# A change to a kernel

A Trainium2 kernel in raw Bass. Each change is traced through the code before it is run; then its result is given, and at the end why.

## The inputs

The reference program's inputs, by name, type and shape:

~~~text
x: float32 [8, 256, 512]
cond_2048: float32 [8, 512]
L0_cond_coupling: float32 [512, 512]
L0_cond_bias: float32 [512]
L0_ffn_gate_up_packed: int32 [2816, 64]
L0_ffn_gate_up_scales: float16 [4, 2816]
L0_ffn_down_packed: int32 [512, 176]
L0_ffn_down_scales: float16 [11, 512]
~~~

## The kernel

This version passes the check below. Parts that the changes do not touch are left out, as marked.

~~~python
from contextlib import ExitStack
import numpy as np
import concourse.bass as bass
from concourse import mybir
F32 = mybir.dt.float32
F16 = mybir.dt.float16
I32 = mybir.dt.int32
ALU = mybir.AluOpType
ACT = mybir.ActivationFunctionType
AX = mybir.AxisListType
B, T, N = 8, 256, 512
I = 1408
P = 128
KT = N // P
HC = KT // 2
HB = HC * B
STEPS = 16
BLOCKS = T // STEPS
STAGES = 4 * STEPS
HS = STEPS // 2
TOK = STEPS * B
UNITS = I // P
UW = 2 * KT * P + N
COPIES = 2
DT, EPSILON, ALPHA, BETA, CLAMP = 0.01, 0.08, 0.7, 0.8, 20.0
S = 65536.0
CH = DT / 2
AH = CH * EPSILON
COEF = [CH, 2 * CH, CH / 3]
STAGE_COEF = [0, 0, 1, 2]
def linear_parts():
    r, p, q1, q2, q3, q4, one = np.eye(7)
    a, b = AH, BETA
    p2 = p + a * (q1 + ALPHA * one - b * p)
    p3 = p + a * (q2 + ALPHA * one - b * p2)
    p4 = p + 2 * a * (q3 + ALPHA * one - b * p3)
    p_next = (-p + p2 + 2 * p3 + p4 + a * (q4 + ALPHA * one - b * p4)) / 3
    return np.stack([q1 + CH * (r - p), q1 + CH * (r - p2), q1 + 2 * CH * (r - p3),
                     (-q1 + q2 + 2 * q3 + q4 + CH * (r - p4)) / 3, p_next])
LINEAR = linear_parts()
ROWS = len(LINEAR)
SUM_R_PARTS = (ROWS - 1) * KT
BY_R, BY_P, BY_Q1, BY_Q2, BY_Q3, BY_Q4, BY_ONE = range(7)
CUBE = [-COEF[STAGE_COEF[i]] / (3 * S * S) for i in range(4)]
SHIFT = [(COEF[STAGE_COEF[i]] + LINEAR[i, BY_Q1 + i]) / CUBE[i] for i in range(4)]
W_SCALE = 64.0
H_SCALE = 2.0 ** -9
Y_SCALE = W_SCALE * H_SCALE
UNPACK_BUFS = 3
FP4_BITS = 2.0 ** 14
EPS = 1e-6
FFN_FIRST = 2
GU_PARTS = 4
DOWN_PARTS = 4
DOWN_LAG = 5
START_LATE = 4
CATCH_UP = 6
def ffn_schedule(late, catch_up):
    gate_ups = [(u, j) for u in range(UNITS) for j in range(2 * GU_PARTS * KT)]
    downs = [(u, j) for u in range(UNITS) for j in range(2 * DOWN_PARTS)]
    down_cost = N // 2 // P
    even = (len(gate_ups) + down_cost * (len(downs) - 2 * DOWN_PARTS)) / STAGES
    at, done, budget, s = {}, {}, 0.0, FFN_FIRST
    while gate_ups or downs:
# ... lines 65 to 80 left out
    def __init__(self, late, catch_up):
        self.pe, gate_up = ffn_schedule(late, catch_up)
        self.silu = {s + 1: u for u, s in gate_up.items()}
        self.h32 = {s + 2: u for u, s in gate_up.items()}
        self.hh = {s + 3: u for u, s in gate_up.items()}
        self.hl = {s + 4: u for u, s in gate_up.items()}
        self.norm_sum = max(self.pe) + 1
        self.norm_root = self.norm_sum + 1
        busy = set(self.h32) | set(self.hl) | {s + STAGES for s in (*self.h32, *self.hl)}
        free = [s for s in range(self.norm_sum + 3, 2 * STAGES) if s not in busy]
        self.norm_out = {s: n for n, s in enumerate(free[:KT])}
        self.end = max(self.norm_out) + 1
    def rest(self):
        return [{s: x for s, x in part.items() if s >= STAGES} for part in
                (self.pe, self.silu, self.h32, self.hh, self.hl)] + [self.norm_sum]
SCHEDULE = Schedule(0, 0)
FIRST_SCHEDULE = Schedule(START_LATE, CATCH_UP)
assert FIRST_SCHEDULE.rest() == SCHEDULE.rest()
assert UNITS % 2 == 1
class Signals:
    def __init__(self, new, tag, parity):
        self.parity = parity
        made = []
        def sem(name):
            made.append(new(f"{name}_{tag}"))
            return made[-1]
        self.q_ready = sem("q_ready")
        self.tanh_hi = sem("tanh_hi")
        self.tanh_32 = sem("tanh_32")
        self.tanh_lo = sem("tanh_lo")
        self.products = sem("products")
        self.squared = sem("squared")
        self.cubed = sem("cubed")
        self.local_in = sem("local_in")
        self.clipped = sem("clipped")
        self.linear0 = sem("linear0")
        self.pool_local = sem("pool_local")
        self.pool_link = sem("pool_link")
        self.p_ready = sem("p_ready")
        self.sum_r_ready = sem("sum_r_ready")
        self.drive_lo = sem("drive_lo")
        self.drive_hi = sem("drive_hi")
        self.xh_ready = sem("xh_ready")
        self.xl_ready = sem("xl_ready")
        self.gu_ready = sem("gu_ready")
        self.silu_ready = sem("silu_ready")
# ... lines 127 to 129 left out
        self.down_done = sem("down_done")
        self.sumsq_ready = sem("sumsq_ready")
        self.rinv_ready = sem("rinv_ready")
        self.out_ready = sem("out_ready")
        self.xres_in = sem("xres_in")
# ... lines 135 to 137 left out
def program(nc, x, drive, cond_t, coupling_t, bias_t, packed, scales, out):
    ctx = ExitStack()
    def sb(name, shape, dt=F32):
        return ctx.enter_context(nc.sbuf_tensor(name, shape, dt))
    def sem(name):
        return ctx.enter_context(nc.semaphore(name))
    with ctx:
        coup = sb("coup", [P, KT, N])
        wscan = sb("wscan", [P, 3, 2, KT, N], F16)
        hist = sb("hist", [P, KT, STEPS, B])
        q_raw = sb("q_raw", [P, KT, B])
        q_stage = [sb(f"q_stage{i}", [P, KT, B]) for i in (2, 3, 4)]
        p_state = sb("p_state", [P, KT, B])
        p_term = sb("p_term", [P, KT, B])
        p_sum = sb("p_sum", [P, KT, B])
        th = [sb(f"th{i}", [P, KT, 2, B], F16) for i in range(2)]
        t32 = sb("t32", [P, KT, B])
        q_sq = sb("q_sq", [P, KT, B])
        q_cub = sb("q_cub", [P, KT, B])
        by = {n: sb(f"by_{n}", [P, ROWS, KT, B]) for n in ("p", "q1", "q2", "q3")}
        constant = sb("constant", [P, ROWS, KT])
        term = sb("term", [P, ROWS, KT, B])
        sum_r = sb("sum_r", [P, STEPS, ROWS, KT, B])
        linear0 = sb("linear0", [P, KT, B])
        sum_p = sb("sum_p", [P, ROWS, KT, B])
        sum_q1 = sb("sum_q1", [P, ROWS, KT, B])
        sum_q2 = sb("sum_q2", [P, ROWS, KT, B])
        sum_q3 = sb("sum_q3", [P, ROWS, KT, B])
        bias = sb("bias", [P, KT])
        dr = sb("dr", [P, STEPS, KT, B])
        wffn = sb("wffn", [P, UNITS, 2, UW], F16)
        raw = [sb(f"raw{i}", [P, UW], I32) for i in range(UNPACK_BUFS)]
# ... lines 170 to 186 left out
        APART = 256
        scan_ps = ctx.enter_context(nc.psum_tensor("scan_ps", [P, 6 * APART], F32))
        gu_ps = [ctx.enter_context(nc.psum_tensor(f"gu_ps{i}", [P, 512], F32)) for i in range(2)]
        y_ps = [ctx.enter_context(nc.psum_tensor(f"y_ps{i}", [P, N], F32)) for i in range(2)]
        wide_prod, three = [], []
        for half in range(2):
# ... lines 193 to 196 left out
        local_ps = scan_ps[:, 2 * APART:4 * APART].rearrange("p (h r) -> p h r", h=2)[:, :, 0:HB]
        def halves(tile):
            return tile.rearrange("p (h c) b -> p h (c b)", h=2)
        scan_in = sem("scan_in")
# ... lines 201 to 213 left out
        def wait_unit(engine, name, f, g, u):
            if u >= 2:
                engine.wait_ge(name(f), u - 1)
            elif g:
                engine.wait_ge(name(g), UNITS - 1 + u)
        def gate_up(pe, f, g, u, j):
# ... lines 220 to 226 left out
            if u == 0 and half == 0 and which == 0:
                pe.wait_ge(f.xl_ready, kt + 1)
            i = nc.tensor.matmul(gu_ps[b][:, half * P:(half + 1) * P], wffn[:, u, part, col:col + P],
                                 tokens[f.parity][:, kt, :], start=(r == 0), stop=(r == GU_PARTS * KT - 1))
            if j == 2 * GU_PARTS * KT - 1:
                i.then_inc(f.gu_ready, 1)
        def down(pe, f, u, j):
            b = (u + f.parity) % 2
            if j == 0:
                pe.wait_ge(f.hl_ready, u + 1)
            which, half = divmod(j, 2)
            part, h = ((0, hh), (0, hl), (1, hh), (1, hl))[which]
            cols = slice(half * N // 2, (half + 1) * N // 2)
            i = nc.tensor.matmul(y_ps[f.parity][:, cols], h[b][:, :], wffn[:, u, part, 2 * KT * P:][:, cols],
                                 start=(u == 0 and j == 0), stop=(u == UNITS - 1 and which == DOWN_PARTS - 1),
                                 skip_group_check=True)
            if j == 2 * DOWN_PARTS - 1:
                i.then_inc(f.down_done, 1)
        def ffn_silu(act, f, g, u):
            b = (u + f.parity) % 2
            act.wait_ge(f.gu_ready, u + 1)
            wait_unit(act, lambda s: s.h32_ready, f, g, u)
            nc.scalar.activation(silu[b][:, :], gu_ps[b][:, 0:P], ACT.Silu,
                                 scale=1.0 / W_SCALE).then_inc(f.silu_ready, 1)
        def ffn_h32(dve, f, g, u):
            b = (u + f.parity) % 2
            dve.wait_ge(f.silu_ready, u + 1)
            wait_unit(dve, lambda s: s.hl_ready, f, g, u)
            nc.vector.scalar_tensor_tensor(h32[b][:, :], gu_ps[b][:, P:2 * P], H_SCALE / W_SCALE,
                                           silu[b][:, :], ALU.mult, ALU.mult).then_inc(f.h32_ready, 1)
        def ffn_hh(act, f, g, u):
            b = (u + f.parity) % 2
            act.wait_ge(f.h32_ready, u + 1)
            wait_unit(act, lambda s: s.down_done, f, g, u)
            nc.scalar.activation(hh[b][:, :], h32[b][:, :], ACT.Copy).then_inc(f.hh_ready, 1)
        def ffn_hl(dve, f, u):
            b = (u + f.parity) % 2
            dve.wait_ge(f.hh_ready, u + 1)
            nc.vector.tensor_tensor(hl[b][:, :], h32[b][:, :], hh[b][:, :], ALU.subtract).then_inc(f.hl_ready, 1)
        def hist_high(act, f, c):
            nc.scalar.activation(xh[f.parity][:, c, :], hist[:, c].rearrange("p t b -> p (t b)"), ACT.Copy,
                                 scale=1.0 / S).then_inc(f.xh_ready, 1)
        def hist_low(dve, f, c):
            dve.wait_ge(f.xh_ready, c + 1)
            nc.vector.scalar_tensor_tensor(xl[f.parity][:, c, :], hist[:, c].rearrange("p t b -> p (t b)"), 1.0 / S,
                                           xh[f.parity][:, c, :], ALU.mult, ALU.subtract).then_inc(f.xl_ready, 1)
        def norm_sum(act, f):
            act.wait_ge(f.down_done, UNITS)
            nc.scalar.activation(junk[:, :], y_ps[f.parity][:, :], ACT.Square,
                                 accum_out=sumsq[:, 0:1]).then_inc(f.sumsq_ready, 1)
        def norm_root(pool, f):
            pool.wait_ge(f.sumsq_ready, 1)
            nc.gpsimd.tensor_scalar(meansq[:, :], sumsq[:, :], 1.0 / N, EPS * Y_SCALE * Y_SCALE,
                                    ALU.mult, ALU.add).then_inc(f.rinv_ready, 1)
            pool.wait_ge(f.rinv_ready, 1)
            nc.gpsimd.tensor_tensor(rinv[:, :], meansq[:, :], mhalf[:, :], ALU.pow).then_inc(f.rinv_ready, 1)
        def norm_out(dve, f, n):
            if n == 0:
                dve.wait_ge(f.rinv_ready, 2)
                dve.wait_ge(f.xres_in, 16)
                dve.wait_ge(f.osb_free, 1)
            c = slice(n * P, (n + 1) * P)
            nc.vector.scalar_tensor_tensor(osb[:, c], y_ps[f.parity][:, c], rinv[:, 0:1], xres[:, c],
                                           ALU.mult, ALU.add).then_inc(f.out_ready, 1)
        def act_ffn(act, plan, f, g, s):
            if s in plan.silu:
                ffn_silu(act, f, g, plan.silu[s])
            if s in plan.hh:
                ffn_hh(act, f, g, plan.hh[s])
            if s == plan.norm_sum:
                norm_sum(act, f)
        def dve_ffn(dve, plan, f, g, s):
            if s in plan.h32:
                ffn_h32(dve, f, g, plan.h32[s])
            if s in plan.hl:
                ffn_hl(dve, f, plan.hl[s])
            if s in plan.norm_out:
                norm_out(dve, f, plan.norm_out[s])
        def pe_ffn(pe, plan, f, g, s):
            for kind, u, j in plan.pe.get(s, []):
                if kind == "gate_up":
                    gate_up(pe, f, g, u, j)
                else:
                    down(pe, f, u, j)
        def sum_drive(n, half, done):
            row, c = divmod(n, KT)
            steps = slice(half * HS, (half + 1) * HS)
            nc.scalar.activation(sum_r[:, steps, row, c, :], dr[:, steps, c, :], ACT.Identity,
                                 bias=constant[:, row, c:c + 1],
                                 scale=float(LINEAR[row, BY_R] * S)).then_inc(done, 1)
        def sp_store(sp, f, k):
            sp.wait_ge(f.out_ready, KT)
            sp.dma_start(x_rows(out, k), osb[:, :]).then_inc(stored, 16)
            sp.wait_ge(stored, 16)
            sp.sem_inc(stored, -16)
        def sp_residual(sp, f, k):
            sp.sem_inc(f.osb_free, 1)
            sp.dma_start(xres[:, :], x_rows(x, k)).then_inc(f.xres_in, 16)
        def x_rows(ap, k):
            return ap.rearrange("b (k t) n -> k t b n", t=STEPS)[k]
        with nc.Block() as block:
            @block.sync
            def _(sp):
                def load_unit(u):
                    b = u % UNPACK_BUFS
                    if u >= UNPACK_BUFS:
                        sp.wait_ge(dq_w32, u - UNPACK_BUFS + 1)
                    words = packed[u].unsqueeze(1)
                    sp.dma_start(raw[b][:, :], words.to_broadcast([P // 8, 8, UW])).then_inc(raw_in[b], 16)
                    sp.dma_start(sc[b][:, :], scales[u:u + 1, :].to_broadcast([P, UW])).then_inc(raw_in[b], 16)
                sp.dma_start(q_raw[:, :, :], cond_t).then_inc(scan_in, 16)
                sp.dma_start(bias[:, :], bias_t).then_inc(scan_in, 16)
                load_unit(0)
                for half in range(2):
                    sp.dma_start(dr[:, half * HS:(half + 1) * HS], drive[half]).then_inc(loaded, 16)
                load_unit(1)
                load_unit(2)
                sp.dma_start(coup[:, :, :], coupling_t).then_inc(coup_in, 16)
                for u in range(3, UNITS):
                    load_unit(u)
                sp.wait_ge(loaded, 32)
            @block.gpsimd
            def _(pool):
                nc.gpsimd.iota(shift[:, :], [[0, 1]], base=P - 1, channel_multiplier=-1).then_inc(iota_done, 1)
                for name, column in (("p", BY_P), ("q1", BY_Q1), ("q2", BY_Q2), ("q3", BY_Q3)):
                    for row in range(1, ROWS):
                        nc.gpsimd.memset(by[name][:, row], float(LINEAR[row, column]))
                nc.gpsimd.memset(mhalf[:, :], -0.5)
                for u in range(UNITS):
                    pool.wait_ge(dq_hi, u + 1)
                    nc.gpsimd.tensor_tensor(wffn[:, u, 1, :], w32[u % UNPACK_BUFS][:, :], wffn[:, u, 0, :],
                                            ALU.subtract).then_inc(dq_lo, 1)
            @block.scalar
            def _(act):
                nc.scalar.preload_act_table(ACT.Silu)
                act.wait_ge(loaded, 32)
                act.wait_ge(constants, ROWS)
                for n in range(SUM_R_PARTS):
                    sum_drive(n, 0, sums_set)
                for u in range(UNITS):
                    act.wait_ge(dq_w32, u + 1)
                    nc.scalar.activation(wffn[:, u, 0, :], w32[u % UNPACK_BUFS][:, :], ACT.Copy).then_inc(dq_hi, 1)
                    if u == 1:
                        act.wait_ge(coup_in, 16)
                        for n, coef in enumerate(COEF):
                            nc.scalar.activation(wscan[:, n, 0], coup[:, :, :], ACT.Copy,
                                                 scale=coef * S).then_inc(coup_hi, 1)
            @block.vector
            def _(dve):
                count = [0]
                def link(ins):
                    count[0] += 1
                    ins.then_inc(setup_link, 1)
                    dve.wait_ge(setup_link, count[0])
                dve.wait_ge(scan_in, 32)
                nc.vector.tensor_scalar(p_state[:, :, :], q_raw[:, :, :], S, None, ALU.mult)
                nc.vector.tensor_scalar(hist[:, :, STEPS - 1, :], q_raw[:, :, :], S, None, ALU.mult)
                for row in range(ROWS):
                    nc.vector.tensor_scalar(constant[:, row], bias[:, :], float(LINEAR[row, BY_R] * S),
                                            float(LINEAR[row, BY_ONE] * S), ALU.mult, ALU.add).then_inc(constants, 1)
                dve.wait_ge(constants, ROWS)
                for c in range(KT):
                    wide = constant[:, ROWS - 1, c:c + 1].unsqueeze(2).to_broadcast([P, STEPS, B])
                    nc.vector.tensor_copy(sum_r[:, :, ROWS - 1, c, :], wide)
                dve.wait_ge(iota_done, 1)
                link(nc.vector.tensor_scalar(shift[:, :], shift[:, :], 7, 2, ALU.bitwise_and,
                                             ALU.logical_shift_left))
                link(nc.vector.tensor_copy(q_raw[:, :, :], hist[:, :, STEPS - 1, :]))
                def unpack(u):
                    b = u % UNPACK_BUFS
                    bits = nib[u % 2]
                    dve.wait_ge(raw_in[b], 32 * (u // UNPACK_BUFS + 1))
                    link(nc.vector.tensor_scalar(bits[:, :], raw[b][:, :], shift[:, 0:1], -(1 << 28),
                                                 ALU.logical_shift_left, ALU.bitwise_and))
                    link(nc.vector.tensor_scalar(bits[:, :], bits[:, :], 3, 0x8E000000 - (1 << 32),
                                                 ALU.arith_shift_right, ALU.bitwise_and))
                    fp4 = bits[:, :].bitcast(F16).rearrange("p (n two) -> p n two", two=2)[:, :, 1]
                    if u >= UNPACK_BUFS:
                        dve.wait_ge(dq_lo, u - UNPACK_BUFS + 1)
                    nc.vector.scalar_tensor_tensor(w32[b][:, :], fp4, FP4_BITS * W_SCALE, sc[b][:, :],
                                                   ALU.mult, ALU.mult).then_inc(dq_w32, 1)
                for u in range(UNPACK_BUFS + 1):
                    unpack(u)
                dve.wait_ge(sums_set, SUM_R_PARTS)
                nc.vector.scalar_tensor_tensor(linear0[:, :, :], p_state[:, :, :], float(LINEAR[0, BY_P]),
                                               sum_r[:, 0, 0], ALU.mult, ALU.add)
                for n, coef in enumerate(COEF):
                    dve.wait_ge(coup_hi, n + 1)
                    nc.vector.scalar_tensor_tensor(wscan[:, n, 1], coup[:, :, :], coef * S, wscan[:, n, 0],
                                                   ALU.mult, ALU.subtract)
                for u in range(UNPACK_BUFS + 1, UNITS):
                    unpack(u)
        def jobs(now, before, ffn, rest, s):
            here = []
            if rest and STAGES + s < SCHEDULE.end:
                here.append((SCHEDULE, before, now, STAGES + s))
            if ffn:
                here.append((SCHEDULE, now, before, s) if rest else (FIRST_SCHEDULE, now, None, s))
            return here
        def sp_block(sp, k, now, before, ffn, rest):
            if before:
                sp.wait_ge(before.sum_r_ready, 2 * SUM_R_PARTS)
            sp.dma_start(dr[:, 0:HS], drive[2 * k + 2]).then_inc(now.drive_lo, 16)
            if rest:
                sp_store(sp, before, k - 2)
            if ffn:
                sp_residual(sp, now, k - 1)
            sp.wait_ge(now.sum_r_ready, SUM_R_PARTS)
            sp.dma_start(dr[:, HS:STEPS], drive[2 * k + 3]).then_inc(now.drive_hi, 16)
        def pe_block(pe, now, before, ffn, rest):
            def couple(s, part, k_half, n_half, tanh_parts=2):
# ... lines 438 to 450 left out
            for s in range(STAGES):
                pe.wait_ge(now.tanh_hi, 2 * s + 1)
                couple(s, 1, 0, 0, 1)
                if s:
                    pe.wait_ge(now.q_ready, 2 * s)
                elif before:
                    pe.wait_ge(before.q_ready, 2 * STAGES)
                couple(s, 1, 0, 1, 1)
                pe.wait_ge(now.tanh_hi, 2 * s + 2)
                couple(s, 1, 1, 0, 1)
                pe.wait_ge(now.tanh_lo, 2 * s + 1)
                couple(s, 0, 0, 0)
                couple(s, 0, 0, 1)
                pe.wait_ge(now.tanh_lo, 2 * s + 2)
                couple(s, 0, 1, 0).then_inc(now.products, 1)
                couple(s, 1, 1, 1)
# ... lines 467 to 469 left out
        def act_block(act, now, before, ffn, rest):
            for s in range(STAGES):
                q = q_raw if s % 4 == 0 else q_stage[s % 4 - 1]
                for half in range(2):
                    c = slice(half * HC, (half + 1) * HC)
                    if s:
                        act.wait_ge(now.q_ready, 2 * s - 1 + half)
                    elif before:
                        act.wait_ge(before.q_ready, 2 * STAGES - 1 + half)
                    nc.scalar.activation(th[s % 2][:, c, 0, :], q[:, c, :], ACT.Tanh,
                                         scale=1.0 / S).then_inc(now.tanh_hi, 1)
                    nc.scalar.activation(t32[:, c, :], q[:, c, :], ACT.Tanh,
                                         scale=1.0 / S).then_inc(now.tanh_32, 1)
                if ffn and s in (1, 2):
                    act.wait_ge(before.clipped, STEPS)
                    for c in range((s - 1) * HC, s * HC):
                        hist_high(act, now, c)
                if s == 1 and before:
                    act.wait_ge(before.drive_hi, 16)
                if s == 2 * SUM_R_PARTS:
                    act.wait_ge(now.drive_lo, 16)
                if s < 2 * SUM_R_PARTS and s % 2 == 1:
                    sum_drive(s // 2, 1, now.sum_r_ready)
                if s >= 2 * SUM_R_PARTS and s % 2 == 0:
                    sum_drive(s // 2 - SUM_R_PARTS, 0, now.sum_r_ready)
                for job in jobs(now, before, ffn, rest, s):
                    act_ffn(act, *job)
        def dve_block(dve, now, before, ffn, rest):
            linear = [linear0[:, :, :], sum_q1[:, 1], sum_q2[:, 2], sum_q3[:, 3]]
            for s in range(STAGES):
                t, i = divmod(s, 4)
                q = hist[:, :, (t - 1) % STEPS, :] if i == 0 else q_stage[i - 1][:, :, :]
                q_next = q_raw if i == 3 else q_stage[i]
                def square():
                    if i:
                        dve.wait_ge(now.q_ready, 2 * s)
                    elif t:
                        dve.wait_ge(now.clipped, t)
                    elif before:
                        dve.wait_ge(before.clipped, STEPS)
                    nc.vector.tensor_tensor(q_sq[:, :, :], q, q, ALU.mult).then_inc(now.squared, 1)
                def cube():
                    dve.wait_ge(now.squared, s + 1)
                    nc.vector.scalar_tensor_tensor(q_cub[:, :, :], q_sq[:, :, :], SHIFT[i], q,
                                                   ALU.add, ALU.mult).then_inc(now.cubed, 1)
                def low_part(half):
                    c = slice(half * HC, (half + 1) * HC)
                    dve.wait_ge(now.tanh_32, 2 * s + 1 + half)
                    nc.vector.tensor_tensor(th[s % 2][:, c, 1, :], t32[:, c, :], th[s % 2][:, c, 0, :],
                                            ALU.subtract).then_inc(now.tanh_lo, 1)
                if i:
                    square()
                    low_part(0)
                    cube()
                    low_part(1)
                else:
                    low_part(0)
                    square()
                    low_part(1)
                    cube()
                dve.wait_ge(now.cubed, s + 1)
                if i:
                    dve.wait_ge(now.pool_local, 3 * t + i)
                elif t:
                    dve.wait_ge(now.linear0, t)
                elif before:
                    dve.wait_ge(before.linear0, STEPS)
                nc.vector.scalar_tensor_tensor(local_ps, halves(q_cub[:, :, :]), CUBE[i], halves(linear[i]),
                                               ALU.mult, ALU.add).then_inc(now.local_in, 1)
                for job in jobs(now, before, ffn, rest, s):
                    dve_ffn(dve, *job)
                if ffn and s in (1, 2):
                    for c in range((s - 1) * HC, s * HC):
                        hist_low(dve, now, c)
                for half in range(2):
                    if half == 0 and i == 0:
                        dve.wait_ge(now.local_in, s + 1)
                    dve.wait_ge(now.products, 2 * s + 1 + half)
                    if half == 0 and i:
                        dve.wait_ge(now.local_in, s + 1)
                    nc.vector.tensor_reduce(q_next[:, half * HC:(half + 1) * HC, :], three[half], AX.X,
                                            ALU.add).then_inc(now.q_ready, 1)
                if i == 3:
                    dve.wait_ge(now.p_ready, t + 1)
                    if t + 1 == HS:
                        dve.wait_ge(now.sum_r_ready, SUM_R_PARTS)
                    if t + 1 == STEPS:
                        dve.wait_ge(now.sum_r_ready, 2 * SUM_R_PARTS)
                    nc.vector.scalar_tensor_tensor(linear0[:, :, :], p_state[:, :, :], float(LINEAR[0, BY_P]),
                                                   sum_r[:, (t + 1) % STEPS, 0], ALU.mult,
                                                   ALU.add).then_inc(now.linear0, 1)
                    dve.wait_ge(now.q_ready, 2 * s + 2)
                    if ffn and t == 0:
                        dve.wait_ge(now.xl_ready, KT)
                    nc.vector.tensor_scalar(hist[:, :, t, :], q_raw[:, :, :], -CLAMP * S, CLAMP * S,
                                            ALU.max, ALU.min).then_inc(now.clipped, 1)
        def pool_block(pool, now, before, ffn, rest):
            links, locals_done = [0], [0]
            def link(ins):
                links[0] += 1
                ins.then_inc(now.pool_link, 1)
                pool.wait_ge(now.pool_link, links[0])
            def to_dve(ins):
                locals_done[0] += 1
                ins.then_inc(now.pool_local, 1)
                pool.wait_ge(now.pool_local, locals_done[0])
            def add_times(to, x, name, base, first, signal):
                rows = slice(first, ROWS)
                wide = x.unsqueeze(1).to_broadcast([P, ROWS - first, KT, B])
                link(nc.gpsimd.tensor_tensor(term[:, rows], wide, by[name][:, rows], ALU.mult))
                signal(nc.gpsimd.tensor_tensor(to[:, rows], term[:, rows], base[:, rows], ALU.add))
            def ffn_part(s):
                for plan, f, _, at in jobs(now, before, ffn, rest, s):
                    if at == plan.norm_root:
                        norm_root(pool, f)
            for t in range(STEPS):
                if t == 0 and before:
                    pool.wait_ge(before.sum_r_ready, 2 * SUM_R_PARTS)
                if t == HS:
                    pool.wait_ge(now.sum_r_ready, SUM_R_PARTS)
                add_times(sum_p, p_state[:, :, :], "p", sum_r[:, t], 1, link)
                ffn_part(4 * t)
                if t:
                    pool.wait_ge(now.clipped, t)
                elif before:
                    pool.wait_ge(before.clipped, STEPS)
                add_times(sum_q1, hist[:, :, (t - 1) % STEPS, :], "q1", sum_p, 1, to_dve)
                ffn_part(4 * t + 1)
                pool.wait_ge(now.q_ready, 8 * t + 2)
                add_times(sum_q2, q_stage[0][:, :, :], "q2", sum_q1, 2, to_dve)
                ffn_part(4 * t + 2)
                pool.wait_ge(now.q_ready, 8 * t + 4)
                add_times(sum_q3, q_stage[1][:, :, :], "q3", sum_q2, 3, to_dve)
                ffn_part(4 * t + 3)
                pool.wait_ge(now.q_ready, 8 * t + 6)
                link(nc.gpsimd.tensor_scalar(p_term[:, :, :], q_stage[2][:, :, :], float(LINEAR[4, BY_Q4]), None,
                                             ALU.mult))
                link(nc.gpsimd.tensor_tensor(p_sum[:, :, :], p_term[:, :, :], sum_q3[:, 4], ALU.add))
                nc.gpsimd.tensor_scalar(p_state[:, :, :], p_sum[:, :, :], -CLAMP * S, CLAMP * S,
                                        ALU.max, ALU.min).then_inc(now.p_ready, 1)
                pool.wait_ge(now.p_ready, t + 1)
                if t == HS and before:
                    pool.wait_ge(now.xres_in, 16)
                    pool.wait_ge(now.down_done, 2)
                    pool.wait_ge(now.drive_lo, 16)
                    if rest:
                        pool.wait_ge(before.out_ready, KT)
                    nc.gpsimd.sem_clear(before.range)
        def sp_tail(sp, now, before):
            sp_store(sp, before, BLOCKS - 2)
            sp_residual(sp, now, BLOCKS - 1)
            sp_store(sp, now, BLOCKS - 1)
            sp.wait_ge(before.drive_hi, 16)
        def pe_tail(pe, now, before):
            for s in range(STAGES, SCHEDULE.end):
                pe_ffn(pe, SCHEDULE, before, now, s)
            for s in range(SCHEDULE.end):
                pe_ffn(pe, SCHEDULE, now, before, s)
        def act_tail(act, now, before):
            act.wait_ge(before.clipped, STEPS)
            for c in range(KT):
                hist_high(act, now, c)
            for s in range(STAGES, SCHEDULE.end):
                act_ffn(act, SCHEDULE, before, now, s)
            for s in range(SCHEDULE.end):
                act_ffn(act, SCHEDULE, now, before, s)
        def dve_tail(dve, now, before):
            for c in range(KT):
                hist_low(dve, now, c)
            for s in range(STAGES, SCHEDULE.end):
                dve_ffn(dve, SCHEDULE, before, now, s)
            for s in range(SCHEDULE.end):
                dve_ffn(dve, SCHEDULE, now, before, s)
        def pool_tail(pool, now, before):
            norm_root(pool, before)
            norm_root(pool, now)
# ... lines 646 to 648 left out
            def _(sp):
                sp_block(sp, 0, even, None, ffn=False, rest=False)
                sp_block(sp, 1, odd, even, ffn=True, rest=False)
                with sp.Fori(1, BLOCKS // 2) as pair:
                    sp_block(sp, 2 * pair, even, odd, ffn=True, rest=True)
                    sp_block(sp, 2 * pair + 1, odd, even, ffn=True, rest=True)
                sp_tail(sp, even, odd)
            @block.tensor
            def _(pe):
                pe_block(pe, even, None, ffn=False, rest=False)
                pe_block(pe, odd, even, ffn=True, rest=False)
                with pe.Fori(1, BLOCKS // 2):
                    pe_block(pe, even, odd, ffn=True, rest=True)
                    pe_block(pe, odd, even, ffn=True, rest=True)
                pe_tail(pe, even, odd)
            @block.scalar
            def _(act):
                act_block(act, even, None, ffn=False, rest=False)
                act_block(act, odd, even, ffn=True, rest=False)
                with act.Fori(1, BLOCKS // 2):
                    act_block(act, even, odd, ffn=True, rest=True)
                    act_block(act, odd, even, ffn=True, rest=True)
                act_tail(act, even, odd)
            @block.vector
            def _(dve):
                dve_block(dve, even, None, ffn=False, rest=False)
                dve_block(dve, odd, even, ffn=True, rest=False)
                with dve.Fori(1, BLOCKS // 2):
                    dve_block(dve, even, odd, ffn=True, rest=True)
                    dve_block(dve, odd, even, ffn=True, rest=True)
                dve_tail(dve, even, odd)
            @block.gpsimd
            def _(pool):
                pool_block(pool, even, None, ffn=False, rest=False)
                pool_block(pool, odd, even, ffn=True, rest=False)
                with pool.Fori(1, BLOCKS // 2):
                    pool_block(pool, even, odd, ffn=True, rest=True)
                    pool_block(pool, odd, even, ffn=True, rest=True)
                pool_tail(pool, even, odd)
def kernel(x, cond_2048, L0_cond_coupling, L0_cond_bias, L0_ffn_gate_up_packed, L0_ffn_gate_up_scales,
# ... lines 689 to 710 left out
    args = [nc.dram_tensor(name, a.shape, mybir.dt.from_np(a.dtype), kind="ExternalInput").ap()
            for name, a in arrays.items()]
    out = nc.dram_tensor("out", (B, T, N), F32, kind="ExternalOutput").ap()
# ... lines 714 to 717 left out
~~~

## The check

Each version is built for the chip and then run in the instruction-level simulator with its race detector on. The run must end, and the outputs must be finite and agree with the reference within bounds. A version can fail by a data race, a semaphore race, a deadlock, NaN or inf, wrong values, a read of memory that it has not written, or a refusal by the build. The simulator fills memory that was never written with NaN and refuses most reads of bytes that still belong to an earlier tile.

## Change 1, to the kernel above

~~~diff
--- before.py
+++ after.py
@@ -37,10 +37,22 @@
     p_next = (-p + p2 + 2 * p3 + p4 + a * (q4 + ALPHA * one - b * p4)) / 3
     return np.stack([q1 + CH * (r - p), q1 + CH * (r - p2), q1 + 2 * CH * (r - p3),
                      (-q1 + q2 + 2 * q3 + q4 + CH * (r - p4)) / 3, p_next])
-LINEAR = linear_parts()
-ROWS = len(LINEAR)
-SUM_R_PARTS = (ROWS - 1) * KT
 BY_R, BY_P, BY_Q1, BY_Q2, BY_Q3, BY_Q4, BY_ONE = range(7)
+P_SHIFT = ALPHA / BETA
+def shifted_parts():
+    linear = linear_parts()
+    linear[:, BY_ONE] += linear[:, BY_P] * P_SHIFT
+    linear[-1, BY_ONE] -= P_SHIFT
+    assert abs(linear[-1, BY_ONE]) < 1e-12 and linear[-1, BY_R] == 0
+    return linear
+LINEAR = shifted_parts()
+ROWS = len(LINEAR) - 1
+SUM_R_PARTS = ROWS * KT
+BY_OWN = [float(x) for x in LINEAR[-1]]
+P_UNIT = BY_OWN[BY_Q4]
+P_ROW = [float(LINEAR[i, BY_P] * P_UNIT) for i in range(ROWS)]
+P_SUM = [BY_OWN[BY_P] * P_UNIT / BY_OWN[BY_Q1], BY_OWN[BY_Q1] / BY_OWN[BY_Q2],
+         BY_OWN[BY_Q2] / BY_OWN[BY_Q3], BY_OWN[BY_Q3] / BY_OWN[BY_Q4]]
 CUBE = [-COEF[STAGE_COEF[i]] / (3 * S * S) for i in range(4)]
 SHIFT = [(COEF[STAGE_COEF[i]] + LINEAR[i, BY_Q1 + i]) / CUBE[i] for i in range(4)]
 W_SCALE = 64.0
@@ -49,6 +61,7 @@
 UNPACK_BUFS = 3
 FP4_BITS = 2.0 ** 14
 EPS = 1e-6
+LOCALS = STEPS * 27
 FFN_FIRST = 2
 GU_PARTS = 4
 DOWN_PARTS = 4
@@ -109,14 +122,9 @@
         self.tanh_32 = sem("tanh_32")
         self.tanh_lo = sem("tanh_lo")
         self.products = sem("products")
-        self.squared = sem("squared")
-        self.cubed = sem("cubed")
-        self.local_in = sem("local_in")
+        self.local = sem("local")
         self.clipped = sem("clipped")
-        self.linear0 = sem("linear0")
-        self.pool_local = sem("pool_local")
-        self.pool_link = sem("pool_link")
-        self.p_ready = sem("p_ready")
+        self.other_cleared = sem("other_cleared")
         self.sum_r_ready = sem("sum_r_ready")
         self.drive_lo = sem("drive_lo")
         self.drive_hi = sem("drive_hi")
@@ -148,21 +156,17 @@
         q_raw = sb("q_raw", [P, KT, B])
         q_stage = [sb(f"q_stage{i}", [P, KT, B]) for i in (2, 3, 4)]
         p_state = sb("p_state", [P, KT, B])
-        p_term = sb("p_term", [P, KT, B])
-        p_sum = sb("p_sum", [P, KT, B])
+        p_part = [sb(f"p_part{i}", [P, KT, B]) for i in range(4)]
         th = [sb(f"th{i}", [P, KT, 2, B], F16) for i in range(2)]
         t32 = sb("t32", [P, KT, B])
         q_sq = sb("q_sq", [P, KT, B])
         q_cub = sb("q_cub", [P, KT, B])
-        by = {n: sb(f"by_{n}", [P, ROWS, KT, B]) for n in ("p", "q1", "q2", "q3")}
         constant = sb("constant", [P, ROWS, KT])
-        term = sb("term", [P, ROWS, KT, B])
         sum_r = sb("sum_r", [P, STEPS, ROWS, KT, B])
-        linear0 = sb("linear0", [P, KT, B])
-        sum_p = sb("sum_p", [P, ROWS, KT, B])
-        sum_q1 = sb("sum_q1", [P, ROWS, KT, B])
-        sum_q2 = sb("sum_q2", [P, ROWS, KT, B])
-        sum_q3 = sb("sum_q3", [P, ROWS, KT, B])
+        with_p = [sb(f"with_p{i}", [P, KT, B]) for i in range(ROWS)]
+        with_q1 = [sb(f"with_q1_{i}", [P, KT, B]) for i in (1, 2, 3)]
+        with_q2 = [sb(f"with_q2_{i}", [P, KT, B]) for i in (2, 3)]
+        with_q3 = sb("with_q3", [P, KT, B])
         bias = sb("bias", [P, KT])
         dr = sb("dr", [P, STEPS, KT, B])
         wffn = sb("wffn", [P, UNITS, 2, UW], F16)
@@ -348,9 +352,6 @@
             @block.gpsimd
             def _(pool):
                 nc.gpsimd.iota(shift[:, :], [[0, 1]], base=P - 1, channel_multiplier=-1).then_inc(iota_done, 1)
-                for name, column in (("p", BY_P), ("q1", BY_Q1), ("q2", BY_Q2), ("q3", BY_Q3)):
-                    for row in range(1, ROWS):
-                        nc.gpsimd.memset(by[name][:, row], float(LINEAR[row, column]))
                 nc.gpsimd.memset(mhalf[:, :], -0.5)
                 for u in range(UNITS):
                     pool.wait_ge(dq_hi, u + 1)
@@ -379,15 +380,12 @@
                     ins.then_inc(setup_link, 1)
                     dve.wait_ge(setup_link, count[0])
                 dve.wait_ge(scan_in, 32)
-                nc.vector.tensor_scalar(p_state[:, :, :], q_raw[:, :, :], S, None, ALU.mult)
+                nc.vector.tensor_scalar(p_state[:, :, :], q_raw[:, :, :], -P_SHIFT, S / P_UNIT, ALU.add, ALU.mult)
                 nc.vector.tensor_scalar(hist[:, :, STEPS - 1, :], q_raw[:, :, :], S, None, ALU.mult)
                 for row in range(ROWS):
                     nc.vector.tensor_scalar(constant[:, row], bias[:, :], float(LINEAR[row, BY_R] * S),
                                             float(LINEAR[row, BY_ONE] * S), ALU.mult, ALU.add).then_inc(constants, 1)
                 dve.wait_ge(constants, ROWS)
-                for c in range(KT):
-                    wide = constant[:, ROWS - 1, c:c + 1].unsqueeze(2).to_broadcast([P, STEPS, B])
-                    nc.vector.tensor_copy(sum_r[:, :, ROWS - 1, c, :], wide)
                 dve.wait_ge(iota_done, 1)
                 link(nc.vector.tensor_scalar(shift[:, :], shift[:, :], 7, 2, ALU.bitwise_and,
                                              ALU.logical_shift_left))
@@ -408,8 +406,9 @@
                 for u in range(UNPACK_BUFS + 1):
                     unpack(u)
                 dve.wait_ge(sums_set, SUM_R_PARTS)
-                nc.vector.scalar_tensor_tensor(linear0[:, :, :], p_state[:, :, :], float(LINEAR[0, BY_P]),
-                                               sum_r[:, 0, 0], ALU.mult, ALU.add)
+                for row in (0, 1):
+                    nc.vector.scalar_tensor_tensor(with_p[row][:, :, :], p_state[:, :, :], P_ROW[row],
+                                                   sum_r[:, 0, row], ALU.mult, ALU.add)
                 for n, coef in enumerate(COEF):
                     dve.wait_ge(coup_hi, n + 1)
                     nc.vector.scalar_tensor_tensor(wscan[:, n, 1], coup[:, :, :], coef * S, wscan[:, n, 0],
@@ -495,126 +494,142 @@
                 for job in jobs(now, before, ffn, rest, s):
                     act_ffn(act, *job)
         def dve_block(dve, now, before, ffn, rest):
-            linear = [linear0[:, :, :], sum_q1[:, 1], sum_q2[:, 2], sum_q3[:, 3]]
-            for s in range(STAGES):
-                t, i = divmod(s, 4)
-                q = hist[:, :, (t - 1) % STEPS, :] if i == 0 else q_stage[i - 1][:, :, :]
+            linear = [with_p[0], with_q1[0], with_q2[0], with_q3]
+            count = [0]
+            def local(ins):
+                count[0] += 1
+                ins.then_inc(now.local, 1)
+                return count[0]
+            def add(to, x, factor, base):
+                return local(nc.vector.scalar_tensor_tensor(to, x, factor, base, ALU.mult, ALU.add))
+            def low_part(s, half):
+                c = slice(half * HC, (half + 1) * HC)
+                dve.wait_ge(now.tanh_32, 2 * s + 1 + half)
+                nc.vector.tensor_tensor(th[s % 2][:, c, 1, :], t32[:, c, :], th[s % 2][:, c, 0, :],
+                                        ALU.subtract).then_inc(now.tanh_lo, 1)
+            def square(q):
+                return local(nc.vector.tensor_tensor(q_sq[:, :, :], q, q, ALU.mult))
+            def cube(i, q):
+                return local(nc.vector.scalar_tensor_tensor(q_cub[:, :, :], q_sq[:, :, :], SHIFT[i], q,
+                                                            ALU.add, ALU.mult))
+            def cube_in(i):
+                return local(nc.vector.scalar_tensor_tensor(local_ps, halves(q_cub[:, :, :]), CUBE[i],
+                                                            halves(linear[i][:, :, :]), ALU.mult, ALU.add))
+            def add_p(row, step):
+                return add(with_p[row][:, :, :], p_state[:, :, :], P_ROW[row], sum_r[:, step % STEPS, row])
+            def finish(s):
+                i = s % 4
                 q_next = q_raw if i == 3 else q_stage[i]
-                def square():
-                    if i:
-                        dve.wait_ge(now.q_ready, 2 * s)
-                    elif t:
-                        dve.wait_ge(now.clipped, t)
-                    elif before:
-                        dve.wait_ge(before.clipped, STEPS)
-                    nc.vector.tensor_tensor(q_sq[:, :, :], q, q, ALU.mult).then_inc(now.squared, 1)
-                def cube():
-                    dve.wait_ge(now.squared, s + 1)
-                    nc.vector.scalar_tensor_tensor(q_cub[:, :, :], q_sq[:, :, :], SHIFT[i], q,
-                                                   ALU.add, ALU.mult).then_inc(now.cubed, 1)
-                def low_part(half):
-                    c = slice(half * HC, (half + 1) * HC)
-                    dve.wait_ge(now.tanh_32, 2 * s + 1 + half)
-                    nc.vector.tensor_tensor(th[s % 2][:, c, 1, :], t32[:, c, :], th[s % 2][:, c, 0, :],
-                                            ALU.subtract).then_inc(now.tanh_lo, 1)
-                if i:
-                    square()
-                    low_part(0)
-                    cube()
-                    low_part(1)
-                else:
-                    low_part(0)
-                    square()
-                    low_part(1)
-                    cube()
-                dve.wait_ge(now.cubed, s + 1)
-                if i:
-                    dve.wait_ge(now.pool_local, 3 * t + i)
-                elif t:
-                    dve.wait_ge(now.linear0, t)
-                elif before:
-                    dve.wait_ge(before.linear0, STEPS)
-                nc.vector.scalar_tensor_tensor(local_ps, halves(q_cub[:, :, :]), CUBE[i], halves(linear[i]),
-                                               ALU.mult, ALU.add).then_inc(now.local_in, 1)
                 for job in jobs(now, before, ffn, rest, s):
                     dve_ffn(dve, *job)
                 if ffn and s in (1, 2):
                     for c in range((s - 1) * HC, s * HC):
                         hist_low(dve, now, c)
+                dve.wait_ge(now.local, in_psum)
                 for half in range(2):
-                    if half == 0 and i == 0:
-                        dve.wait_ge(now.local_in, s + 1)
                     dve.wait_ge(now.products, 2 * s + 1 + half)
-                    if half == 0 and i:
-                        dve.wait_ge(now.local_in, s + 1)
                     nc.vector.tensor_reduce(q_next[:, half * HC:(half + 1) * HC, :], three[half], AX.X,
                                             ALU.add).then_inc(now.q_ready, 1)
-                if i == 3:
-                    dve.wait_ge(now.p_ready, t + 1)
-                    if t + 1 == HS:
-                        dve.wait_ge(now.sum_r_ready, SUM_R_PARTS)
-                    if t + 1 == STEPS:
-                        dve.wait_ge(now.sum_r_ready, 2 * SUM_R_PARTS)
-                    nc.vector.scalar_tensor_tensor(linear0[:, :, :], p_state[:, :, :], float(LINEAR[0, BY_P]),
-                                                   sum_r[:, (t + 1) % STEPS, 0], ALU.mult,
-                                                   ALU.add).then_inc(now.linear0, 1)
-                    dve.wait_ge(now.q_ready, 2 * s + 2)
-                    if ffn and t == 0:
-                        dve.wait_ge(now.xl_ready, KT)
-                    nc.vector.tensor_scalar(hist[:, :, t, :], q_raw[:, :, :], -CLAMP * S, CLAMP * S,
-                                            ALU.max, ALU.min).then_inc(now.clipped, 1)
+            for t in range(STEPS):
+                q1 = hist[:, :, (t - 1) % STEPS, :]
+                q2, q3, q4 = (x[:, :, :] for x in q_stage)
+                s = 4 * t
+                if t == 0 and before:
+                    dve.wait_ge(before.local, LOCALS)
+                if t == HS:
+                    dve.wait_ge(now.sum_r_ready, SUM_R_PARTS)
+                if t == STEPS - 4 and before:
+                    dve.wait_ge(now.other_cleared, 1)
+                add_p(2, t)
+                low_part(s, 0)
+                if t:
+                    dve.wait_ge(now.clipped, t)
+                elif before:
+                    dve.wait_ge(before.clipped, STEPS)
+                squared = square(q1)
+                low_part(s, 1)
+                add_p(3, t)
+                dve.wait_ge(now.local, squared)
+                cubed = cube(0, q1)
+                add(with_q1[0][:, :, :], q1, float(LINEAR[1, BY_Q1]), with_p[1][:, :, :])
+                dve.wait_ge(now.local, cubed)
+                in_psum = cube_in(0)
+                finish(s)
+                s = 4 * t + 1
+                dve.wait_ge(now.q_ready, 2 * s)
+                squared = square(q2)
+                add(with_q1[1][:, :, :], q1, float(LINEAR[2, BY_Q1]), with_p[2][:, :, :])
+                dve.wait_ge(now.local, squared)
+                cubed = cube(1, q2)
+                low_part(s, 0)
+                dve.wait_ge(now.local, cubed)
+                in_psum = cube_in(1)
+                low_part(s, 1)
+                p1 = add(p_part[0][:, :, :], p_state[:, :, :], P_SUM[0], q1)
+                add(with_q1[2][:, :, :], q1, float(LINEAR[3, BY_Q1]), with_p[3][:, :, :])
+                add(with_q2[0][:, :, :], q2, float(LINEAR[2, BY_Q2]), with_q1[1][:, :, :])
+                finish(s)
+                s = 4 * t + 2
+                dve.wait_ge(now.q_ready, 2 * s)
+                squared = square(q3)
+                p2 = add(p_part[1][:, :, :], p_part[0][:, :, :], P_SUM[1], q2)
+                dve.wait_ge(now.local, squared)
+                cubed = cube(2, q3)
+                low_part(s, 0)
+                dve.wait_ge(now.local, cubed)
+                in_psum = cube_in(2)
+                low_part(s, 1)
+                added = add(with_q2[1][:, :, :], q2, float(LINEAR[3, BY_Q2]), with_q1[2][:, :, :])
+                p3 = add(p_part[2][:, :, :], p_part[1][:, :, :], P_SUM[2], q3)
+                dve.wait_ge(now.local, added)
+                add(with_q3[:, :, :], q3, float(LINEAR[3, BY_Q3]), with_q2[1][:, :, :])
+                finish(s)
+                s = 4 * t + 3
+                dve.wait_ge(now.q_ready, 2 * s)
+                squared = square(q4)
+                p4 = add(p_part[3][:, :, :], p_part[2][:, :, :], P_SUM[3], q4)
+                dve.wait_ge(now.local, squared)
+                cubed = cube(3, q4)
+                low_part(s, 0)
+                dve.wait_ge(now.local, p4)
+                p_next = local(nc.vector.tensor_scalar(p_state[:, :, :], p_part[3][:, :, :],
+                                                       (-CLAMP - P_SHIFT) * S / P_UNIT, (CLAMP - P_SHIFT) * S / P_UNIT,
+                                                       ALU.max, ALU.min))
+                dve.wait_ge(now.local, cubed)
+                in_psum = cube_in(3)
+                low_part(s, 1)
+                dve.wait_ge(now.local, p_next)
+                if t + 1 == HS:
+                    dve.wait_ge(now.sum_r_ready, KT)
+                if t + 1 == STEPS:
+                    dve.wait_ge(now.sum_r_ready, SUM_R_PARTS + KT)
+                add_p(0, t + 1)
+                finish(s)
+                if t + 1 == HS:
+                    dve.wait_ge(now.sum_r_ready, 2 * KT)
+                if t + 1 == STEPS:
+                    dve.wait_ge(now.sum_r_ready, 2 * SUM_R_PARTS)
+                add_p(1, t + 1)
+                dve.wait_ge(now.q_ready, 2 * s + 2)
+                if ffn and t == 0:
+                    dve.wait_ge(now.xl_ready, KT)
+                nc.vector.tensor_scalar(hist[:, :, t, :], q_raw[:, :, :], -CLAMP * S, CLAMP * S,
+                                        ALU.max, ALU.min).then_inc(now.clipped, 1)
+            assert count[0] == LOCALS
         def pool_block(pool, now, before, ffn, rest):
-            links, locals_done = [0], [0]
-            def link(ins):
-                links[0] += 1
-                ins.then_inc(now.pool_link, 1)
-                pool.wait_ge(now.pool_link, links[0])
-            def to_dve(ins):
-                locals_done[0] += 1
-                ins.then_inc(now.pool_local, 1)
-                pool.wait_ge(now.pool_local, locals_done[0])
-            def add_times(to, x, name, base, first, signal):
-                rows = slice(first, ROWS)
-                wide = x.unsqueeze(1).to_broadcast([P, ROWS - first, KT, B])
-                link(nc.gpsimd.tensor_tensor(term[:, rows], wide, by[name][:, rows], ALU.mult))
-                signal(nc.gpsimd.tensor_tensor(to[:, rows], term[:, rows], base[:, rows], ALU.add))
-            def ffn_part(s):
+            for s in range(STAGES):
                 for plan, f, _, at in jobs(now, before, ffn, rest, s):
                     if at == plan.norm_root:
                         norm_root(pool, f)
-            for t in range(STEPS):
-                if t == 0 and before:
-                    pool.wait_ge(before.sum_r_ready, 2 * SUM_R_PARTS)
-                if t == HS:
-                    pool.wait_ge(now.sum_r_ready, SUM_R_PARTS)
-                add_times(sum_p, p_state[:, :, :], "p", sum_r[:, t], 1, link)
-                ffn_part(4 * t)
-                if t:
-                    pool.wait_ge(now.clipped, t)
-                elif before:
-                    pool.wait_ge(before.clipped, STEPS)
-                add_times(sum_q1, hist[:, :, (t - 1) % STEPS, :], "q1", sum_p, 1, to_dve)
-                ffn_part(4 * t + 1)
-                pool.wait_ge(now.q_ready, 8 * t + 2)
-                add_times(sum_q2, q_stage[0][:, :, :], "q2", sum_q1, 2, to_dve)
-                ffn_part(4 * t + 2)
-                pool.wait_ge(now.q_ready, 8 * t + 4)
-                add_times(sum_q3, q_stage[1][:, :, :], "q3", sum_q2, 3, to_dve)
-                ffn_part(4 * t + 3)
-                pool.wait_ge(now.q_ready, 8 * t + 6)
-                link(nc.gpsimd.tensor_scalar(p_term[:, :, :], q_stage[2][:, :, :], float(LINEAR[4, BY_Q4]), None,
-                                             ALU.mult))
-                link(nc.gpsimd.tensor_tensor(p_sum[:, :, :], p_term[:, :, :], sum_q3[:, 4], ALU.add))
-                nc.gpsimd.tensor_scalar(p_state[:, :, :], p_sum[:, :, :], -CLAMP * S, CLAMP * S,
-                                        ALU.max, ALU.min).then_inc(now.p_ready, 1)
-                pool.wait_ge(now.p_ready, t + 1)
-                if t == HS and before:
-                    pool.wait_ge(now.xres_in, 16)
-                    pool.wait_ge(now.down_done, 2)
-                    pool.wait_ge(now.drive_lo, 16)
-                    if rest:
-                        pool.wait_ge(before.out_ready, KT)
-                    nc.gpsimd.sem_clear(before.range)
+            if before:
+                pool.wait_ge(now.clipped, HS)
+                pool.wait_ge(now.xres_in, 16)
+                pool.wait_ge(now.down_done, 2)
+                pool.wait_ge(now.drive_lo, 16)
+                if rest:
+                    pool.wait_ge(before.out_ready, KT)
+                nc.gpsimd.sem_clear(before.range)
+                pool.sem_inc(now.other_cleared, 1)
         def sp_tail(sp, now, before):
             sp_store(sp, before, BLOCKS - 2)
             sp_residual(sp, now, BLOCKS - 1)
~~~

### Trace

1. The diff, in order.
   - Constants: `LINEAR` is shifted by `P_SHIFT`; `ROWS` goes 5 to 4; `SUM_R_PARTS` stays 4*4 = 16; `P_UNIT`, `P_ROW`, `P_SUM` and `LOCALS = 432` are new.
   - Signals: `local` and `other_cleared` replace seven semaphores.
   - Buffers: `p_part`, `with_p`, `with_q1`, `with_q2`, `with_q3` replace `by`, `term`, the `sum_p`/`sum_q` tiles and `linear0`.
   - Setup: memsets and the row-4 copies of `sum_r` go; `p_state` is shifted; `with_p[0]` and `with_p[1]` are seeded.
   - `dve_block`: rewritten, with the linear sums moved onto Vector.
   - `pool_block`: only `norm_root`, a clear and one increment.

2. Does the algebra hold? Stored P is S(p - 0.875)/b4. `P_SUM` gives part0 = S*bp*p'/b1 + q1, then factors b1/b2, b2/b3, b3/b4, ending at S*p'_next/b4. The own row has no drive, and its constant vanishes because p = ALPHA/BETA is the fixed point at q = 0, so the assert holds. b4 = AH/3 is about 1.3e-4 and positive, so the max/min bounds keep their order; the largest value is about 1e10, safe in fp32. Row 1 adds q1, row 2 adds q1 and q2, row 3 adds q1, q2 and q3, and `SHIFT[i]` supplies each row's own q. The initial `(q_raw - P_SHIFT) * S / P_UNIT` matches. Values agree up to rounding.

3. Does `assert count[0] == LOCALS` hold? Stage 0 makes counts 1-6 (p row 2, square, p row 3, cube, with_q1[0], cube_in). Stage 1 makes 7-13, stage 2 makes 14-20, stage 3 makes 21-25 and then rows 0 and 1 as 26 and 27. 16*27 = 432. `in_psum` is bound in `dve_block` before each `finish` call.

4. Are Vector's own read-after-writes covered? The Trainium skill (VectorE) says its pipeline flush does not make them safe and a semaphore is needed. Offsets within one t:
   - cube 4 waits 2; cube_in 6 waits 4, which also covers with_p[0], written at the previous 26.
   - with_q1[0] (5) reads with_p[1] (previous 27), covered by the wait for 2.
   - with_q1[1] (8) reads with_p[2] (1), covered by earlier waits.
   - cube_in 10 reads with_q1[0] (5), covered by the wait for 9.
   - with_q1[2] (12) reads with_p[3] (3), and with_q2[0] (13) reads 8; both lie behind 9.
   - with_q3 (20) waits `added` (18); p3 (19) reads 15, behind the wait for 16.
   - p_next (24) waits p4 (22); row 0 (26) waits p_next.

5. p2 (15) reads `p_part[0]` (11), but `finish(1)` waits only for 10. Is 11 open? Stage 2 starts with `dve.wait_ge(now.q_ready, 2 * s)`. The two reductions that raise it come after 11 on the same strict FIFO queue, and their completion stands behind it. The same wait covers p4's read of `p_part[2]` (19), while cube_in 17 reads with_q2[0] (13) behind it as well. The kernel's setup already relies on this shape, where `p_state` has no increment of its own. This closes on the q_ready wait.

6. Block edge: with_p[1] gets its 432nd increment at t = 15, and the next block waits `before.local, LOCALS` at t = 0. In block 0 the seeds come from the setup block; `sums_set` 16 covers all four rows, and the older `p_state` write lies behind many linked waits. The line that opens the main block is left out, but setup values already crossed that edge.

7. `sum_r` readiness. Half 1 is written at s = 1, 3, ..., 31, row-major with KT = 4. At t = 7 the wait for 4 covers row 0, the wait for 8 covers row 1, and at t = 8 the wait for 16 precedes `add_p(2, 8)`. At t = 15 the wait for 20 covers row 0 step 0, and 32 covers row 1 and also rows 2 and 3 for the next block. Scalar issues part 32 at s = 62, so Vector at s = 63 cannot hang.

8. Can Scalar overwrite `sum_r` while Vector reads it? Half 0 is rewritten from s = 32, after Scalar waits q_ready 64. Every read of steps 0-7 precedes that reduction on Vector, including rows 0 and 1 of step 7 at t = 6. `add_p(1, 8)` follows it but touches step 8. Half 1 is rewritten from s = 1 of the next block, behind now.q_ready 2 and all of the previous t = 15. No overlap is left.

9. Other buffers: the last reads of q_stage precede their rewrites in Vector order, with a wait on `now.local` or `now.q_ready` in between that covers them, and low_part has waited tanh_32 before each rewrite. `hist[:, :, 0]` still waits xl_ready. `local_ps` keeps its address, its writer and its place before `products`; `finish` waits `in_psum` before reducing. Each new Vector operand is a same-shape fp32 SBUF tile except that output, and at most one tensor is in PSUM (none among the inputs of cube_in).

10. Semaphore clear. Block k clears `before.range` after now.clipped 8. Old waits: Vector's on before.local and before.clipped lie before clipped 1. Scalar's on before.q_ready, before.drive_hi and before.clipped lie before its tanh increments that Vector waits. Tensor's is before products. Sync's wait on before.sum_r_ready lies before the drive_lo DMA, and its out_ready wait before xres_in. Pool waits for now.clipped 8, drive_lo and xres_in. FFN waits on the old signals for u < 2 lie behind down_done 2. Late increments of before.local are covered by the 432 wait.

11. Is the clear ordered before reuse, with Pool's p_ready and pool_local handshakes gone? Pool then does `pool.sem_inc(now.other_cleared, 1)` and Vector waits for it at t = 12 (s = 48). Next-block users follow: Sync needs sum_r_ready 32 from s = 62; Scalar needs q_ready 127; Tensor's last tanh_lo wait follows Vector's s = 63. `other_cleared` lies in the parity's own range and is cleared one block later, after clipped 8, past its wait. Block 0 neither clears nor waits; block 1 clears even, block 2 clears odd. The tail reuses even after block 15's t = 12.

12. Could the t = 12 wait deadlock? Pool needs down_done 2 and, with rest, out_ready 4. The old Pool stopped for the same conditions at t = 8, and Vector would have stalled near s = 37 for pool_local, so in the passing version both arrive before about stage 37. Stage 48 is later and the schedule is unchanged.

13. Pool's loose pace: `rinv` of the next norm_root is rewritten only after Pool has waited before.out_ready 4; in the tail, norm_sum of the last block follows Vector's earlier norm_out through the h32 chain. No removed increment has a printed wait remaining. `Signals.range` and parts of `pe_block` are left out and carry no finding.

14. Weighing: no fault found. The riskiest new access is Pool's clear running loose from the scan, closed by `dve.wait_ge(now.other_cleared, 1)`; next is p2's read of `p_part[0]`, closed by the q_ready wait. The forecast is a pass; remaining doubt lies in how the detector orders the clear and the `sem_inc` after it.

Verdict before the run: it passes the check (chance of passing: 84 in 100).

### Result

The version passed the check.

## Why change 1 passed

A near version failed with a semaphore race:

~~~text
SemaphoreRace: SP (I-302) increments semaphore 123:drive_lo_even from 0 to 16 but is not ordered after Pool (I-19121), which cleared it: on hardware the increment may land before that and be discarded.
~~~

From that version to this one:

~~~diff
--- before.py
+++ after.py
@@ -125,4 +125,5 @@
         self.local = sem("local")
         self.clipped = sem("clipped")
+        self.other_cleared = sem("other_cleared")
         self.sum_r_ready = sem("sum_r_ready")
         self.drive_lo = sem("drive_lo")
@@ -538,4 +539,6 @@
                 if t == HS:
                     dve.wait_ge(now.sum_r_ready, SUM_R_PARTS)
+                if t == STEPS - 4 and before:
+                    dve.wait_ge(now.other_cleared, 1)
                 add_p(2, t)
                 low_part(s, 0)
@@ -627,4 +630,5 @@
                     pool.wait_ge(before.out_ready, KT)
                 nc.gpsimd.sem_clear(before.range)
+                pool.sem_inc(now.other_cleared, 1)
         def sp_tail(sp, now, before):
             sp_store(sp, before, BLOCKS - 2)
~~~

The change takes the scan work off Pool, and with it the handshakes `dve.wait_ge(now.p_ready, t + 1)` and `dve.wait_ge(now.pool_local, 3 * t + i)`. In the kernel before it, these stopped Vector from running far past Pool's `nc.gpsimd.sem_clear(before.range)`. Without them nothing that the next block's first `drive_lo` increment waits for comes after the clear; Pool's later `norm_root` still feeds Vector through `rinv_ready`, but only in the next block.

The near version lacks exactly the replacement: the semaphore, the Vector wait and the Pool increment. Its message says SP raises `drive_lo_even` from 0 to 16 with no order after Pool's clear. On hardware the increment may land first and be discarded.

Here `pool.sem_inc(now.other_cleared, 1)` follows the clear, and Vector waits at `t == STEPS - 4`, that is t = 12, s = 48. Scalar's part 32 of `sum_r_ready` is issued at s = 62, where Scalar has waited `q_ready` 124, which Vector raises only after that wait. SP's next-block `sp.wait_ge(before.sum_r_ready, 2 * SUM_R_PARTS)` needs 32 and stands before the `drive_lo` transfer. So clear, Vector, Scalar and SP form one chain.

The deciding rule comes from the message: a new increment, one meant to count after the clear of its semaphore, must be ordered after that clear. The chain comes from the code.

The trace in hindsight. The forecast was right. Step 11 decided it: it asked what orders the clear before reuse once the Pool handshakes are gone, and found the wait at t = 12 and SP's need of `sum_r_ready` 32. Steps 4, 5 and 8 close the other new risks, Vector's reads of its own results and the rewriting of `sum_r`. Step 6 rests partly on the unseen line that opens the main block. Step 11's claim that `other_cleared` lies in the cleared range rests on the left-out end of `Signals`, as step 13 concedes for `Signals.range`. The pass settles step 14's doubt about how the detector orders the clear and the following increment, and step 12's question of deadlock in the simulator; no chip run is shown.

To carry over. When work moves off the engine that also clears a set of reused semaphores, check that a chain of waits still leads from the clear to every engine's first new increment or wait on that set, since the removed data handshakes may have been the only such chain.
